# A change to a kernel

A Trainium2 kernel in raw Bass. Each change is traced through the code before it is run; then its result is given, and at the end why.

## The inputs

From the reference program:

~~~python
kernel_name = 'mk_perceiver_d1_seqx_r4_7ed362'
~~~

The reference program's inputs, by name, type and shape:

~~~text
x: float32 [1, 256, 512]
ctx_2048: float32 [1, 4096, 512]
mask_BxSx4224_bf0: bool [1, 256, 1056]
L0_xattn_wq: float32 [512, 512]
L0_xattn_wk: float32 [512, 512]
L0_xattn_wv: float32 [512, 512]
L0_xattn_wo: float32 [512, 512]
L0_attn_Wqa: float32 [512, 192]
L0_attn_g_qa: float32 [192]
L0_attn_Wqb: float32 [192, 3072]
L0_attn_Wkva: float32 [512, 192]
L0_attn_g_kva: float32 [128]
L0_attn_Wkvb: float32 [128, 4096]
L0_attn_Wo: float32 [2048, 512]
L0_ffn_router_w: float32 [512, 32]
L0_ffn_router_bias: float32 [32]
L0_ffn_w_gate: float32 [32, 512, 256]
L0_ffn_w_up: float32 [32, 512, 256]
L0_ffn_w_down: float32 [32, 256, 512]
L0_ffn_sw_gate: float32 [512, 512]
L0_ffn_sw_up: float32 [512, 512]
L0_ffn_sw_down: float32 [512, 512]
~~~

## The kernel

This version passes the check below. Parts that the changes do not touch are left out, as marked.

~~~python
from contextlib import ExitStack
import numpy as np
import concourse.bass as bass
from concourse import mybir
F32 = mybir.dt.float32
F32R = mybir.dt.float32r
ALU = mybir.AluOpType
ACT = mybir.ActivationFunctionType
AX = mybir.AxisListType.X
P = 128
T = 256
D = 512
NC = D // P
CTX = 4096
NG = CTX // 512
KEYS = CTX + T
HEADS, NOPE, ROPE, VDIM = 16, 128, 64, 128
Q_RANK, KV_RANK = 192, 128
QR2 = Q_RANK // 2
PAIRS = HEADS // 2
E, GROUPS, TOP_GROUPS, TOP, I = 32, 8, 4, 8, 256
PER = E // GROUPS
SHARED = 2
NE = E + SHARED
ROUTED_SCALE = 2.5
LN_EPS, RMS_EPS = 1e-5, 1e-6
XSCALE = 1.0 / float(np.sqrt(D))
MSCALE = float(NOPE + ROPE) ** -0.5
MASKED = -1e30
TAKEN = -3e38
T_WQ, T_WK, T_CT, T_WV, T_CN, T_WO, T_QKV, T_M = 0, 1, 2, 10, 11, 19, 20, 21
T_E = T_M + PAIRS
OFF = (0, 1280, 2304)
SLOT = 3072
X_SIZES = (1024, 1024)
Q_SIZES = (768, 768)
M_SIZES = (1024, 1024)
E_SIZES = (1280, 1024, 768)
C_ID, C_MASK, C_COS, C_SIN, C_RW, C_BIAS, C_GQ, C_GKV, C_TIE = 0, 128, 384, 640, 896, 1024, 1088, 1280, 1408
C_END = C_TIE + 2 * GROUPS * GROUPS
F01 = dict(ln1=1, s_even=2, s_new=6, pt_even=7, ot=11, ln2=12, rope=13, y=14, ln3=15, h_t=16, moe=16)
F23 = dict(q=1, s_odd=2, pt_new=6, pt_odd=7, ot=11, qkv=12, rope=13, scores=14, pt=15, ln3=30, moe=30)
F45 = dict(ln1=1, k=2, v=3, wo=4, ln2=5, c=6)
F4 = dict(q=7, o_last=15, rows=16, moe=17)
F5 = dict(k0=7, k=6, o=9, o_last=22, rows=23, moe=24)
F67 = dict(pv=1, c=2, rows=11)
F6 = dict(v=3, router=12, moe=13)
F7 = dict(rope_t=3, score=12, moe=13)
V_LN1, V_Q, V_K, V_V, V_PT, V_OT, V_LN2, V_C, V_M0 = 1, 5, 7, 9, 11, 29, 33, 37, 41
V_MLA = V_M0 + 4
PER_PAIR = 7
V_LN3 = V_MLA + (PAIRS - 1) * PER_PAIR + 4
V_H = V_LN3 + 4
class Tile:
    def __init__(self, j, s):
        self.slot = s % 2
        self.loaded = (j + (s // 2 + 1)) * 16
        self.number = j * 2 + s
    def split(self, k):
        return self.number + 1 if k < 2 else self.number + (1 - T_E)
    def free(self, k):
        return self.number - 1 if k < 2 else self.number + (-1 - T_E)
def perceiver_layer(nc, x, small, wq, wk, wv, wo, ctx_t, ctx_n, w_qkv, w_rope, w_mla, w_exp, out):
    with ExitStack() as ctx:
        def sb(name, shape, dt=F32):
            return ctx.enter_context(nc.sbuf_tensor(name, shape, dt))
        def sem(name):
            return ctx.enter_context(nc.semaphore(name))
        bank = [ctx.enter_context(nc.psum_tensor(f"bank{b}", [P, 512], F32)) for b in range(8)]
# ... lines 70 to 72 left out
        smalls = sb("smalls", [P, C_END])
# ... lines 74 to 89 left out
        sums = sb("sums", [P, 2, NG + 1])
# ... lines 91 to 101 left out
        operands = sb("operands", [P, 11776], F32R)
        def op(at, *shape):
            v = operands[:, at:at + int(np.prod(shape))]
            names = "abc"[:len(shape)]
            if len(shape) == 1:
                return v
            return v.rearrange(f"p ({' '.join(names)}) -> p {' '.join(names)}",
                               **dict(zip(names[1:], shape[1:])))
        q_hi, q_lo = op(0, NC, T), op(1024, NC, T)
        k_hi, k_lo = op(2048, NC, T), op(3072, NC, T)
        v_hi, v_lo = op(4096, 2, D), op(5120, 2, D)
        pt_hi, pt_lo = op(6144, 2, 2, 512), op(8192, 2, 2, 512)
        ot_hi, ot_lo = op(0, NC, T), op(1024, NC, T)
        qc_hi, qc_lo = op(2048, 2, T), op(2560, 2, T)
        ckr_hi, ckr_lo = op(3072, 3, T), op(3840, 3, T)
        kvc_hi, kvc_lo = ckr_hi[:, 0, :], ckr_lo[:, 0, :]
        kr_hi, kr_lo = ckr_hi[:, 1:3, :], ckr_lo[:, 1:3, :]
        mq_hi, mq_lo = op(4608, 2, T), op(5120, 2, T)
        mk_hi, mk_lo = op(5632, 2, T), op(6144, 2, T)
        qr_hi, qr_lo = op(6656, T), op(6912, T)
        mv_hi, mv_lo = op(7168, 2, 2, T), op(8192, 2, 2, T)
        mpt_hi, mpt_lo = op(9216, 2, 384), op(9984, 2, 384)
        mo_hi, mo_lo = op(10752, 2, T), op(11264, 2, T)
        h_hi, h_lo = op(0, 2, 512), op(1024, 2, 512)
        scores = sb("scores", [P, 2, KEYS])
        def row(at, n):
            return scores[:, 0, at:at + n]
        squares = row(1664, 320)
        qkv_row = row(2176, 768).rearrange("p (h n) -> p h n", h=2)
        qc_row = row(1024, 384).rearrange("p (h n) -> p h n", h=2)
        kvc_row = row(1408, 256).rearrange("p (h n) -> p h n", h=2)
        kr_cos, kr_sin = row(256, ROPE), row(320, ROPE)
        kr_row = row(384, 512).rearrange("p (h n) -> p h n", h=2)
        pair_probs = row(2176, 768).rearrange("p (h n) -> p h n", h=2)
        last_probs = row(2176, 256), row(2432, 512)
        last_pt_hi, last_pt_lo = (op(9216, 256), op(9472, 512)), (op(9984, 256), op(10240, 512))
        q_raw = scores[:, 1, 0:2048].rearrange("p (h n) -> p h n", h=2)
        q_cos = scores[:, 1, 2048:2304].rearrange("p (h n) -> p h n", h=2)
        q_sin = scores[:, 1, 2304:2560].rearrange("p (h n) -> p h n", h=2)
# ... lines 141 to 144 left out
        def route(at, n):
            return scores[:, 1, 2048 + at:2048 + at + n]
# ... lines 147 to 154 left out
        bank_full = [sem(f"bank_full{b}") for b in range(8)]
# ... lines 156 to 164 left out
        s_copied = sem("s_copied")
        s_max = sem("s_max")
        bias_ready = sem("bias_ready")
        p_ready = sem("p_ready")
        o_ready = sem("o_ready")
        res_done = sem("res_done")
        kr_zeroed = sem("kr_zeroed")
        kr_part = sem("kr_part")
        kr_done = sem("kr_done")
        rows_ready = sem("rows_ready")
        m_max_ready = sem("m_max_ready")
        m_bias_ready = sem("m_bias_ready")
        m_exp = sem("m_exp")
        m_inv_ready = sem("m_inv_ready")
        m_norm = sem("m_norm")
        rope_w_loaded = sem("rope_w_loaded")
# ... lines 181 to 186 left out
        rope_part = sem("rope_part")
# ... lines 188 to 194 left out
        stored = sem("stored")
        def split_hi(act, t, k, sizes, first=False):
            act.wait_ge((loaded_b if k else loaded_a)[t.slot], t.loaded)
            if not first:
                act.wait_ge(used[k], t.free(k))
            at, n = OFF[k], sizes[k]
            act.copy(w_hi[:, t.slot, at:at + n], raw[:, t.slot, at:at + n]).then_inc(hi_split[k], 1)
        def split_lo(eng, t, k, sizes):
            eng.wait_ge(hi_split[k], t.split(k))
            at, n = OFF[k], sizes[k]
            eng.tensor_tensor(w_lo[:, t.slot, at:at + n], raw[:, t.slot, at:at + n],
                              w_hi[:, t.slot, at:at + n].bitcast(F32), ALU.subtract) \
               .then_inc(lo_split[k], 1)
        def out_hi(act, b, full, hi, n, rows=slice(0, P), at=0, scale=1.0):
            act.wait_ge(bank_full[b], full)
            act.activation(hi, bank[b][rows, at:at + n], ACT.Copy, scale=scale).then_inc(ev_hi, 1)
        def out_lo(dve, b, number, hi, lo, n, rows=slice(0, P), at=0):
            dve.wait_ge(ev_hi, number)
            dve.tensor_tensor(lo, bank[b][rows, at:at + n], hi.bitcast(F32), ALU.subtract) \
               .then_inc(ev_lo, 1)
        def flat(v):
            return v.rearrange("p a b -> p (a b)")
        def half(h):
            return slice(h * P, h * P + P)
        def chunks(v, b, h, rows, at, n):
            return v[rows, at:at + n, half(h)], bank[b][rows, 0:n * P].rearrange("p (c n) -> p c n", c=n)
        def half_hi(act, b, full, hi, h, n, rows=slice(0, P), at=0):
            act.wait_ge(bank_full[b], full)
            to, result = chunks(hi, b, h, rows, at, n)
            act.activation(to, result, ACT.Copy).then_inc(ev_hi, 1)
        def half_lo(dve, b, number, hi, lo, h, n, rows=slice(0, P), at=0):
            dve.wait_ge(ev_hi, number)
            to, result = chunks(lo, b, h, rows, at, n)
            dve.tensor_tensor(to, result, hi[rows, at:at + n, half(h)].bitcast(F32), ALU.subtract) \
               .then_inc(ev_lo, 1)
        def tokens_hi(act, b, full, hi, h):
            for k in range(2):
                half_hi(act, b + k, full, hi, h, 2, at=2 * k)
        def tokens_lo(dve, b, number, hi, lo, h):
            for k in range(2):
                half_lo(dve, b + k, number + k, hi, lo, h, 2, at=2 * k)
        def turn_queries(eng, pair, parts):
            at = pair * P
            cos, sin = (smalls[:, c:c + 2 * P].rearrange("p (h n) -> p h n", h=2) for c in (C_COS, C_SIN))
            eng.tensor_tensor(q_cos, q_raw[:, :, at:at + P], cos, ALU.mult).then_inc(rope_part, 1)
            for a in range(2):
                to, other = a * ROPE, at + (1 - a) * ROPE
                eng.tensor_tensor(q_sin[:, :, to:to + ROPE], q_raw[:, :, other:other + ROPE],
                                  sin[:, :, to:to + ROPE], ALU.mult).then_inc(rope_part, 1)
            eng.wait_ge(rope_part, parts + 3)
            eng.tensor_tensor(q_rope, q_cos, q_sin, ALU.add).then_inc(rope_ready, 1)
        block = ctx.enter_context(nc.Block())
        @block.sync
        def _(sp):
            def load(t, src, sizes, first=False):
                for part, k, at, n in ((loaded_a, 0, 0, sizes[0]), (loaded_b, 1, sizes[0], sum(sizes[1:]))):
                    if not first:
                        sp.wait_ge(lo_split[k], t.free(k))
                    sp.dma_start(raw[:, t.slot, OFF[k]:OFF[k] + n], src[:, at:at + n]).then_inc(part[t.slot], 16)
            for h in range(2):
                sp.dma_start(res[:, h, :], x[:, h, :]).then_inc(x_loaded[h], 16)
            sp.dma_start(smalls[:, C_ID:C_MASK], small[:, C_ID:C_MASK]).then_inc(ident_loaded, 16)
            load(Tile(0, T_WQ), wq, X_SIZES, first=True)
            sp.dma_start(smalls[:, C_MASK:C_END], small[:, C_MASK:C_END]).then_inc(small_loaded, 16)
            load(Tile(0, T_WK), wk, X_SIZES, first=True)
            sp.dma_start(probs[0:QR2].rearrange("p a b c -> p (a b c)"), w_rope[0:QR2, :]).then_inc(rope_w_loaded, 16)
            with sp.Fori(0, NG // 2) as j:
                for s in range(2):
# ... lines 263 to 282 left out
        def _(pe):
            ident = smalls[:, C_ID:C_ID + P]
            def product(o, a, b, start, stop, told=None):
                ins = pe.matmul(o, a[0], b[0], start=start, stop=False)
                if told is not None:
                    ins.then_inc(told, 1)
                pe.matmul(o, a[0], b[1], start=False, stop=False)
                return pe.matmul(o, a[1], b[0], start=False, stop=stop)
            def ready(t, k):
                pe.wait_ge(lo_split[k], t.split(k))
            def wcols(t, at, n, rows=P):
                return w_hi[0:rows, t.slot, at:at + n], w_lo[0:rows, t.slot, at:at + n]
            def x_chunk(t, c, at=0, n=512):
                return wcols(t, OFF[c // 2] + (c % 2) * 512 + at, n)
            def transpose_half(src, h, b, ready_sem, count, told=None):
                pe.wait_ge(ready_sem, count)
                for c in range(NC):
                    ins = pe.transpose(bank[b + c // 2][:, (c % 2) * P:(c % 2) * P + P],
                                       src[:, h, c * P:c * P + P], ident)
                    if told is not None and c == 0:
                        ins.then_inc(told, 1)
                    if c % 2:
                        ins.then_inc(bank_full[b + c // 2], 1)
# ... lines 306 to 370 left out
            def transpose_probs(ring, exps, blocks=4, told=None):
                for h in range(2):
                    pe.wait_ge(p_ready, exps + (h + 1))
                    for k in range(blocks):
                        ins = pe.transpose(bank[2 * ring + h][:, k * P:k * P + P],
                                           probs[:, ring, h, k * P:k * P + P], ident)
                        if told is not None and h == k == 0:
                            ins.then_inc(told, 1)
                    ins.then_inc(bank_full[2 * ring + h], 1)
# ... lines 380 to 414 left out
            def transpose_q(h):
                pe.wait_ge(qc_ready, h + 1)
                for c in range(2):
                    ins = pe.transpose(bank[4 + 2 * h][0:QR2, c * P:c * P + P],
                                       qc_row[:, h, c * QR2:c * QR2 + QR2], ident)
                ins.then_inc(bank_full[4 + 2 * h], 1)
            def transpose_kv(h):
                pe.wait_ge(rows_ready, h + 1)
                pe.transpose(bank[5 + 2 * h][:, 0:P], kvc_row[:, h, :], ident)
                for d in range(2):
                    ins = pe.transpose(bank[5 + 2 * h][:, (d + 1) * P:(d + 2) * P],
                                       kr_row[:, h, d * P:d * P + P], ident)
                ins.then_inc(bank_full[5 + 2 * h], 1)
            def qkv_half(h, midway):
                t = Tile(0, T_QKV)
                for c in range(NC):
                    if c % 2 == 0:
                        pe.wait_ge(ev_lo, V_LN2 + 2 * h + c // 2)
                    if h == 0 and c % 2 == 0:
                        ready(t, c // 2)
                    ins = product(bank[2 + h][:, 0:384], (xt_hi[:, c, half(h)], xt_lo[:, c, half(h)]),
                                  wcols(t, OFF[c // 2] + (c % 2) * 384, 384), c == 0, c == NC - 1)
                    if h == 1 and c == 1:
                        ins.then_inc(used[0], 1)
                    if c == 1:
                        midway()
                ins.then_inc(bank_full[2 + h], 1)
# ... lines 442 to 455 left out
            pe.wait_ge(rope_w_lo, 2)
            pe.wait_ge(ev_lo, V_C)
            rope_queries(0, midway=lambda: transpose_q(1), told=used[1])
            transpose_kv(0)
            pe.wait_ge(ev_lo, V_C + 1)
            rope_queries(1, midway=lambda: transpose_kv(1))
            def project_pair(t, out_split):
# ... lines 463 to 477 left out
            def rope_transpose(rope, told=None):
                pe.wait_ge(rope_ready, rope)
                for h in range(2):
                    ins = pe.transpose(bank[7][:, half(h)], q_rope[:, h, :], ident)
                    if told is not None and h == 0:
                        ins.then_inc(told, 1)
                ins.then_inc(bank_full[7], 1)
            def score_pair(told=None):
                for hd in range(2):
                    for h, at, n in ((1, 0, T), (0, T, P)):
                        o = bank[2 + hd][:, at:at + n]
                        product(o, (mq_hi[:, hd, half(h)], mq_lo[:, hd, half(h)]),
                                (mk_hi[:, hd, 0:n], mk_lo[:, hd, 0:n]), True, False,
                                told if hd == 0 and h == 1 else None)
                        ins = product(o, (qr_hi[:, half(h)], qr_lo[:, half(h)]),
                                      (kr_hi[:, hd, 0:n], kr_lo[:, hd, 0:n]), False, True)
                    ins.then_inc(bank_full[2 + hd], 1)
            def transpose_pair(normed, told=None):
                for hd in range(2):
                    pe.wait_ge(m_norm, normed + 2 * (hd + 1))
                    for dst, src in ((0, T), (P, 0), (T, P)):
                        ins = pe.transpose(bank[2 + hd][:, dst:dst + P], pair_probs[:, hd, src:src + P], ident)
                        if told is not None and hd == dst == 0:
                            ins.then_inc(told, 1)
                    ins.then_inc(bank_full[2 + hd], 1)
            def values_pair(ring, number):
                for hd in range(2):
                    pe.wait_ge(ev_lo, number + hd)
                    a = slice(hd * VDIM, hd * VDIM + VDIM)
                    product(bank[5][:, hd * T:hd * T + T], (mv_hi[:, ring, 0, a], mv_lo[:, ring, 0, a]),
                            (mpt_hi[:, hd, 0:T], mpt_lo[:, hd, 0:T]), True, False)
                    ins = product(bank[5][:, hd * T + P:hd * T + T], (mv_hi[:, ring, 1, a], mv_lo[:, ring, 1, a]),
                                  (mpt_hi[:, hd, T:T + P], mpt_lo[:, hd, T:T + P]), False, True)
                ins.then_inc(bank_full[5], 1)
            def out_pair(t, first=False, last=False, halves=(0, 1)):
                ready(t, 1)
                for h in halves:
                    for hd in range(2):
                        ins = product(bank[h][:, :], (mo_hi[:, hd, half(h)], mo_lo[:, hd, half(h)]),
                                      wcols(t, OFF[1] + hd * 512, 512), first and hd == 0, last and hd == 1)
                    if last:
                        ins.then_inc(bank_full[h], 1)
                if not last and 1 in halves:
                    ins.then_inc(used[1], 1)
            def pair_step(j, s, first_out=False):
                n = j * (2 * PER_PAIR) + s * PER_PAIR
                start = isinstance(j, int) and s == 0
# ... lines 525 to 543 left out
                pair_step(j, 2)
                pair_step(j, 3)
            pair_step(0, 6)
            n = V_MLA + (PAIRS - 1) * PER_PAIR
            last = Tile(0, T_M + PAIRS - 1)
            ring = (PAIRS - 1) % 2
            def score_last(h):
                n = (h + 1) * P
                for hd in range(2):
                    o = bank[2 + h][:, hd * n:hd * n + n]
                    product(o, (mq_hi[:, hd, half(h)], mq_lo[:, hd, half(h)]),
                            (mk_hi[:, hd, 0:n], mk_lo[:, hd, 0:n]), True, False)
                    ins = product(o, (qr_hi[:, half(h)], qr_lo[:, half(h)]),
                                  (kr_hi[:, hd, 0:n], kr_lo[:, hd, 0:n]), False, True)
                ins.then_inc(bank_full[2 + h], 1)
            def transpose_last(h):
                pe.wait_ge(m_norm, 4 * (PAIRS - 1) + 2 * (h + 1))
                for k in range(2 * (h + 1)):
                    ins = pe.transpose(bank[2 + h][:, k * P:k * P + P], last_probs[h][:, k * P:k * P + P], ident)
                ins.then_inc(bank_full[2 + h], 1)
            def values_last(h):
                for hd in range(2):
                    a = slice(hd * VDIM, hd * VDIM + VDIM)
                    for key in range(h + 1):
                        p = slice((hd * (h + 1) + key) * P, (hd * (h + 1) + key + 1) * P)
                        ins = product(bank[4 + h][:, hd * P:hd * P + P],
                                      (mv_hi[:, ring, key, a], mv_lo[:, ring, key, a]),
                                      (last_pt_hi[h][:, p], last_pt_lo[h][:, p]), key == 0, key == h)
                ins.then_inc(bank_full[4 + h], 1)
            pe.wait_ge(ev_lo, n - 3)
            score_last(0)
            score_last(1)
            pe.wait_ge(ev_lo, n - 1)
            out_pair(Tile(0, T_M + PAIRS - 2), halves=(0,))
            transpose_last(0)
            out_pair(Tile(0, T_M + PAIRS - 2), halves=(1,))
            pe.wait_ge(ev_lo, n)
            values_last(0)
# ... lines 582 to 603 left out
            def transpose_hidden(s):
                pe.wait_ge(row_hidden, s + 3)
                for h in range(2):
                    for m in range(2):
                        ins = pe.transpose(bank[s][:, m * T + h * P:m * T + h * P + P],
                                           h_row[:, s, h * I + m * P:h * I + m * P + P], ident)
                ins.then_inc(bank_full[s], 1)
# ... lines 611 to 670 left out
        def _(act):
# ... lines 672 to 702 left out
            def exps(ring, at, n, sum_at):
                for h in range(2):
                    act.activation(probs[:, ring, h, 0:n], scores[:, h, at], ACT.Exp, bias=exp_bias[:, h:h + 1],
                                   scale=XSCALE, accum_out=sums[:, h, sum_at]).then_inc(p_ready, 1)
            def probs_hi(ring, full, n=512):
                for h in range(2):
                    out_hi(act, 2 * ring + h, full, pt_hi[:, ring, h, 0:n], n)
# ... lines 710 to 732 left out
            tokens_hi(act, 0, F01["ln2"], xt_hi, 0)
            split_hi(act, Tile(0, T_M), 1, M_SIZES)
            tokens_hi(act, 4, F45["ln2"], xt_hi, 1)
            def compressed_q_hi(h):
                half_hi(act, 4 + 2 * h, (F45 if h == 0 else F67)["c"], qc_hi, h, 2, rows=slice(0, QR2))
            def compressed_kv_hi(h):
                half_hi(act, 5 + 2 * h, (F45 if h == 0 else F67)["c"], ckr_hi, h, 3)
            def rope_rows(h, g):
                b = 2 * h + g
                act.wait_ge(bank_full[b], (F01 if b < 2 else F23)["rope"])
                act.copy(q_raw[:, h, g * 512:g * 512 + 512], bank[b][:, :]).then_inc(q_raw_ready, 1)
            compressed_q_hi(0)
            split_hi(act, Tile(0, T_M + 1), 0, M_SIZES)
# ... lines 746 to 752 left out
            def pair_q_hi(j, s):
                out_hi(act, 4, j * 2 + (F4["q"] + s), flat(mq_hi[:, :, :]), 512)
            def pair_k_hi(j, s):
                out_hi(act, 5, F5["k0"] if isinstance(j, int) and s == 0 else j * 4 + (F5["k"] + 2 * s),
                       flat(mk_hi[:, :, :]), 512)
            def pair_v_hi(j, s):
                out_hi(act, 6, j * 2 + (F6["v"] + s), flat(mv_hi[:, s % 2, :, :]), 512)
            def pair_exps(j, s):
                for hd in range(2):
                    act.wait_ge(m_bias_ready, j * 4 + (2 * s + hd + 1))
                    for h, at, n in ((1, 0, T), (0, T, P)):
                        k = 2 * hd + h
                        p = pair_probs[:, hd, at:at + n]
                        act.activation(p, p, ACT.Exp, bias=m_bias[:, k:k + 1], scale=q_scale[:, h:h + 1],
                                       accum_out=m_sum[:, k:k + 1]).then_inc(m_exp, 1)
            def pair_probs_hi(j, s):
                for hd in range(2):
                    out_hi(act, 2 + hd, j * 4 + (F23["pt"] + 2 * s), mpt_hi[:, hd, :], 384)
            def rope_hi(j, s):
                out_hi(act, 7, j * 2 + (F7["rope_t"] + s), qr_hi, T)
            def pair_step(j, s, sizes=M_SIZES):
                pair_exps(j, s)
                pair_q_hi(j, s + 1)
                pair_k_hi(j, s + 1)
                split_hi(act, Tile(j, T_M + s + 2), 0, sizes)
                pair_probs_hi(j, s)
                rope_hi(j, s + 1)
                pair_v_hi(j, s + 1)
                out_hi(act, 5, j * 4 + (F5["o"] + 2 * s), flat(mo_hi[:, :, :]), 512)
                split_hi(act, Tile(j, T_M + s + 1), 1, M_SIZES)
# ... lines 783 to 793 left out
            def last_exps(h):
                act.wait_ge(m_bias_ready, 2 * (PAIRS - 1) + h + 1)
                n = (h + 1) * P
                for hd in range(2):
                    k = 2 * h + hd
                    p = last_probs[h][:, hd * n:hd * n + n]
                    act.activation(p, p, ACT.Exp, bias=m_bias[:, k:k + 1], scale=q_scale[:, h:h + 1],
                                   accum_out=m_sum[:, k:k + 1]).then_inc(m_exp, 1)
            def last_probs_hi(h):
                out_hi(act, 2 + h, F23["pt"] + 2 * (PAIRS - 1), last_pt_hi[h], 256 * (h + 1))
# ... lines 804 to 815 left out
            def rows_silu(s, h):
                b = 4 + 2 * h + s
                act.wait_ge(bank_full[b], (F67 if h else F5 if s else F4)["rows"])
                act.activation(gate_act[:, s, h * I:h * I + I], bank[b][:, 0:I], ACT.Silu).then_inc(row_silu, 1)
# ... lines 820 to 851 left out
        def _(dve):
            step = [0]
            def then(ins):
                step[0] += 1
                ins.then_inc(vec, 1)
                dve.wait_ge(vec, step[0])
            def norm_stats(h, midway=None):
                then(dve.bn_stats(stat[:, h, :], res[:, h, :]))
                if midway is not None:
                    midway()
                then(dve.bn_aggr(mean_var[:, h, :], stat[:, h, :]))
                dve.tensor_scalar(var_eps[:, h:h + 1], mean_var[:, h, 1:2], LN_EPS, None, ALU.add) \
                   .then_inc(var_ready, 1)
            def normalize(h, roots):
                dve.wait_ge(rstd_ready, roots)
                dve.tensor_scalar(xn[:, h, :], res[:, h, :], mean_var[:, h, 0:1], rstd[:, h:h + 1],
                                  ALU.subtract, ALU.mult).then_inc(xn_ready, 1)
            def add_to_residual(b, full, h, number):
                dve.wait_ge(bank_full[b + h], full)
                dve.tensor_tensor(res[:, h, :], bank[b + h][:, :], res[:, h, :], ALU.add) \
                   .then_inc(res_done, 1)
                dve.wait_ge(res_done, number)
            def split_pair_lo(number, b, hi, lo):
                for k in range(2):
                    out_lo(dve, b + k, number + k, flat(hi[:, 2 * k:2 * k + 2, :]),
                           flat(lo[:, 2 * k:2 * k + 2, :]), 512)
# ... lines 878 to 914 left out
            then(dve.tensor_reduce(neg_max[:, :], row_max[:, :, :], AX, ALU.max, negate=True))
            dve.tensor_scalar(exp_bias[:, :], neg_max[:, :], XSCALE, None, ALU.mult).then_inc(bias_ready, 1)
            for k in range(2):
                split_lo(dve, Tile(0, T_CN), k, X_SIZES)
            for b in range(2):
                out_lo(dve, 4 + b, V_V + b, v_hi[:, b, :], v_lo[:, b, :], 512)
            def probs_lo(ring, number, n=512):
                for h in range(2):
                    out_lo(dve, 2 * ring + h, number + h, pt_hi[:, ring, h, 0:n], pt_lo[:, ring, h, 0:n], n)
# ... lines 924 to 931 left out
            for s in (NG - 1, NG):
                for k in range(2):
                    split_lo(dve, Tile(0, T_CN + s), k, X_SIZES)
            dve.wait_ge(p_ready, 2 * (NG + 1))
            then(dve.tensor_reduce(row_sum[:, :], sums[:, :, :], AX, ALU.add))
            then(dve.reciprocal(row_inv[:, :], row_sum[:, :]))
            dve.memset(kr_row[:, :, :], 0.0).then_inc(kr_zeroed, 1)
            def normalize_output(h):
                dve.wait_ge(bank_full[6 + h], F67["pv"])
                dve.tensor_scalar(o_row[:, h, :], bank[6 + h][:, :], row_inv[:, h:h + 1], None, ALU.mult) \
                   .then_inc(o_ready, 1)
            def center(h, midway=None):
                then(dve.bn_stats(stat[:, h, :], res[:, h, :]))
                if midway is not None:
                    midway()
                then(dve.bn_aggr(mean_var[:, h, :], stat[:, h, :]))
                dve.tensor_scalar(xn[:, h, :], res[:, h, :], mean_var[:, h, 0:1], None, ALU.subtract) \
                   .then_inc(xn_ready, 1)
                dve.tensor_scalar(var_eps[:, h:h + 1], mean_var[:, h, 1:2], LN_EPS, None, ALU.add) \
                   .then_inc(var_ready, 1)
            def gained_q(h):
                dve.wait_ge(bank_full[2 + h], F23["qkv"])
                dve.tensor_tensor(qc_row[:, h, :], bank[2 + h][:, 0:Q_RANK], smalls[:, C_GQ:C_GQ + Q_RANK],
                                  ALU.mult).then_inc(qc_ready, 1)
            def scaled_rows(h):
                dve.wait_ge(rstd_ready, 3 + h)
                dve.tensor_scalar(qkv_row[:, h, :], bank[2 + h][:, 0:384], rstd[:, h:h + 1], None, ALU.mult) \
                   .then_inc(qkv_scaled, 1)
                dve.wait_ge(qkv_scaled, h + 1)
            def mean_square(h, k):
                at, n = ((0, Q_RANK), (Q_RANK, KV_RANK))[k]
                v = qkv_row[:, h, at:at + n]
                ins = dve.tensor_tensor_reduce(squares[:, k * Q_RANK:k * Q_RANK + n], v, v, 1.0 / n, RMS_EPS, ALU.mult,
                                               ALU.add, var_eps[:, 2 + 2 * h + k:3 + 2 * h + k])
                if k == 1:
                    ins.then_inc(var_ready, 1)
            def halves_of(v):
                return v.rearrange("p (a n) -> p a n", a=2)
            def rope_keys(h):
                raw_k = halves_of(qkv_row[:, h, Q_RANK + KV_RANK:384])
                cos, sin = (halves_of(smalls[:, at + h * P:at + (h + 1) * P]) for at in (C_COS, C_SIN))
                dve.tensor_tensor(halves_of(kr_cos), raw_k, cos[:, :, 0:R2], ALU.mult).then_inc(kr_part, 1)
                for a in range(2):
                    dve.tensor_tensor(kr_sin[:, a * R2:a * R2 + R2], raw_k[:, 1 - a, :], sin[:, a, 0:R2], ALU.mult) \
                       .then_inc(kr_part, 1)
                dve.wait_ge(kr_part, 3 * h + 3)
                for hd in range(2):
                    dve.tensor_tensor(halves_of(kr_row[:, h, hd * P:hd * P + P])[:, :, hd * R2:hd * R2 + R2],
                                      halves_of(kr_cos), halves_of(kr_sin), ALU.add).then_inc(kr_done, 1)
            def kv_rows(h):
                dve.wait_ge(rstd_ready, 5 + h)
                dve.wait_ge(kr_done, 2 * h + 2)
                dve.scalar_tensor_tensor(out=kvc_row[:, h, :], in0=qkv_row[:, h, Q_RANK:Q_RANK + KV_RANK],
                                         scalar=rstd[:, 3 + 2 * h:4 + 2 * h], in1=smalls[:, C_GKV:C_GKV + KV_RANK],
                                         op0=ALU.mult, op1=ALU.mult).then_inc(rows_ready, 1)
            def query_scales():
                roots = rstd[:, 2:6].rearrange("p (h k) -> p h k", k=2)[:, :, 0]
                then(dve.tensor_tensor(q_root[:, :], roots, rstd[:, 0:2], ALU.mult))
                dve.tensor_scalar(q_neg[:, :], q_root[:, :], -MSCALE, None, ALU.mult).then_inc(q_scale_ready, 1)
                dve.tensor_scalar(q_scale[:, :], q_root[:, :], MSCALE, None, ALU.mult).then_inc(q_scale_ready, 1)
                dve.wait_ge(q_scale_ready, 2)
            def compressed_q_lo(h):
                half_lo(dve, 4 + 2 * h, V_C + h, qc_hi, qc_lo, h, 2, rows=slice(0, QR2))
            def compressed_kv_lo(h):
                half_lo(dve, 5 + 2 * h, V_C + 2 + h, ckr_hi, ckr_lo, h, 3)
            R2 = ROPE // 2
            normalize_output(0)
            tokens_lo(dve, 0, V_OT, ot_hi, ot_lo, 0)
            normalize_output(1)
            split_lo(dve, Tile(0, T_QKV), 0, Q_SIZES)
            tokens_lo(dve, 2, V_OT + 2, ot_hi, ot_lo, 1)
# ... lines 1003 to 1011 left out
            compressed_q_lo(0)
            mean_square(0, 1)
            gained_q(1)
            scaled_rows(1)
            mean_square(1, 0)
            mean_square(1, 1)
            dve.wait_ge(kr_zeroed, 1)
            rope_keys(0)
            kv_rows(0)
            compressed_q_lo(1)
            rope_keys(1)
            kv_rows(1)
            compressed_kv_lo(0)
# ... lines 1025 to 1028 left out
            query_scales()
            def masked_max(b, at, n, to, k):
                dve.tensor_tensor_reduce(to, bank[b][:, at:at + n], smalls[:, C_MASK + T - n:C_MASK + T], 1.0, TAKEN,
                                         ALU.add, ALU.max, m_max[:, k:k + 1]).then_inc(m_max_ready, 1)
            def head_bias(j, s, hd):
                dve.wait_ge(bank_full[2 + hd], j * 4 + (F23["scores"] + 2 * s))
                for h, at, n in ((1, 0, T), (0, T, P)):
                    masked_max(2 + hd, at, n, pair_probs[:, hd, at:at + n], 2 * hd + h)
                dve.wait_ge(m_max_ready, j * 8 + (4 * s + 2 * hd + 2))
                k = slice(2 * hd, 2 * hd + 2)
                dve.tensor_tensor(m_bias[:, k], m_max[:, k], q_neg[:, :], ALU.mult).then_inc(m_bias_ready, 1)
            def head_normalize(j, s, hd):
                dve.wait_ge(m_exp, j * 8 + (4 * s + 2 * hd + 2))
                k = slice(2 * hd, 2 * hd + 2)
                dve.reciprocal(m_inv[:, k], m_sum[:, k]).then_inc(m_inv_ready, 1)
                dve.wait_ge(m_inv_ready, j * 4 + (2 * s + hd + 1))
                for h, at, n in ((1, 0, T), (0, T, P)):
                    v = pair_probs[:, hd, at:at + n]
                    dve.tensor_scalar(v, v, m_inv[:, 2 * hd + h:2 * hd + h + 1], None, ALU.mult).then_inc(m_norm, 1)
            def pair_out_lo(n):
                out_lo(dve, 5, n, flat(mo_hi[:, :, :]), flat(mo_lo[:, :, :]), 512)
            def pair_qk_lo(n):
                out_lo(dve, 4, n, flat(mq_hi[:, :, :]), flat(mq_lo[:, :, :]), 512)
                out_lo(dve, 5, n + 1, flat(mk_hi[:, :, :]), flat(mk_lo[:, :, :]), 512)
            def pair_probs_lo(n):
                for hd in range(2):
                    out_lo(dve, 2 + hd, n + hd, mpt_hi[:, hd, :], mpt_lo[:, hd, :], 384)
# ... lines 1056 to 1078 left out
            def last_bias(h):
                dve.wait_ge(bank_full[2 + h], F23["scores"] + 2 * (PAIRS - 1))
                n = (h + 1) * P
                for hd in range(2):
                    masked_max(2 + h, hd * n, n, last_probs[h][:, hd * n:hd * n + n], 2 * h + hd)
                dve.wait_ge(m_max_ready, 4 * (PAIRS - 1) + 2 * (h + 1))
                k = slice(2 * h, 2 * h + 2)
                dve.tensor_scalar(m_bias[:, k], m_max[:, k], q_neg[:, h:h + 1], None, ALU.mult) \
                   .then_inc(m_bias_ready, 1)
            def last_normalize(h):
                dve.wait_ge(m_exp, 4 * (PAIRS - 1) + 2 * (h + 1))
                k = slice(2 * h, 2 * h + 2)
                dve.reciprocal(m_inv[:, k], m_sum[:, k]).then_inc(m_inv_ready, 1)
                dve.wait_ge(m_inv_ready, 2 * (PAIRS - 1) + h + 1)
                n = (h + 1) * P
                for hd in range(2):
                    v = last_probs[h][:, hd * n:hd * n + n]
                    dve.tensor_scalar(v, v, m_inv[:, 2 * h + hd:2 * h + hd + 1], None, ALU.mult) \
                       .then_inc(m_norm, 1)
            def last_probs_lo(h):
                out_lo(dve, 2 + h, n + 2 * h, last_pt_hi[h], last_pt_lo[h], 256 * (h + 1))
# ... lines 1100 to 1122 left out
            def rows_hidden(s, h):
                dve.wait_ge(row_silu, 2 * h + s + 1)
                b = 4 + 2 * h + s
                dve.tensor_tensor(h_row[:, s, h * I:h * I + I], bank[b][:, I:2 * I], gate_act[:, s, h * I:h * I + I],
                                  ALU.mult).then_inc(row_hidden, 1)
# ... lines 1128 to 1144 left out
            def pairs_of(v):
                g = v.rearrange("p (g n) -> p g n", n=PER)
                return g[:, :, 0:2], g[:, :, 2:4]
            def by2(v):
                return v[:, 0:32].rearrange("p (g n) -> p g n", n=2)
            def expert_add(j, s):
                for h in range(2):
                    b = 4 + 2 * (s % 2) + h
                    first = {4: F4, 5: F5, 6: F6, 7: F7}[b]["moe"]
                    dve.wait_ge(bank_full[b], j + (first + s // 2))
                    dve.wait_ge(res_done, j * 4 + (3 + 2 * s + h))
                    w = weights[:, h, bass.ds(j * 2 + s, 1)]
                    dve.scalar_tensor_tensor(out=res[:, h, :], in0=bank[b][:, :], scalar=w, in1=res[:, h, :],
                                             op0=ALU.mult, op1=ALU.add).then_inc(res_done, 1)
# ... lines 1159 to 1179 left out
            def cubed(v):
                return v.rearrange("p (h i k) -> p h i k", h=2, i=GROUPS)
# ... lines 1182 to 1202 left out
            def expert_hidden(j, s):
                dve.wait_ge(silu_ready, j * 2 + (s - 1))
                up = 2 * (s % 2) + 1
                dve.wait_ge(bank_full[up], j + ((F01 if s % 2 == 0 else F23)["moe"] + s // 2))
                dve.tensor_tensor(h_row[:, s % 2, :], bank[up][:, :], gate_act[:, s % 2, :], ALU.mult) \
                   .then_inc(h_ready, 1)
                dve.wait_ge(ev_hi, j * 2 + (V_H + s))
                dve.tensor_tensor(h_lo[:, s % 2, :], h_row[:, s % 2, :], h_hi[:, s % 2, :].bitcast(F32),
                                  ALU.subtract).then_inc(ev_lo, 1)
# ... lines 1212 to 1226 left out
            def root(n, at, cols):
                pool.wait_ge(var_ready, n)
                pool.tensor_tensor(rstd[:, at:at + cols], var_eps[:, at:at + cols], power[:, at:at + cols],
                                   ALU.pow).then_inc(rstd_ready, 1)
# ... lines 1231 to 1242 left out
def _rope_tables():
    half = np.arange(0, ROPE, 2, dtype=np.float32) / np.float32(ROPE)
    inv = (np.float32(1.0) / np.power(np.float32(10000.0), half)).astype(np.float32)
    ang = np.arange(T, dtype=np.float32)[:, None] * inv[None, :]
    ang = np.concatenate([ang, ang], axis=-1).astype(np.float32)
    sign = np.where(np.arange(ROPE) < ROPE // 2, np.float32(-1), np.float32(1))
    return np.cos(ang), np.sin(ang) * sign
def _chunked(w):
    return np.ascontiguousarray(w.reshape(NC, P, -1).transpose(1, 0, 2).reshape(P, -1))
def kernel(**inputs):
# ... lines 1253 to 1255 left out
    rows = a["x"][0].reshape(2, P, D).transpose(1, 0, 2)
    small = np.zeros((P, C_END), np.float32)
    small[:, C_ID:C_ID + P] = np.eye(P, dtype=np.float32)
    small[:, C_MASK + P:C_MASK + T] = np.triu(np.full((P, P), MASKED, np.float32), 1)
    cos, sin = _rope_tables()
    for at, table in ((C_COS, cos), (C_SIN, sin)):
        table = np.repeat(table.reshape(2, P, 2, 1, ROPE // 2), 2, axis=3)
        small[:, at:at + 2 * P] = table.reshape(2, P, P).transpose(1, 0, 2).reshape(P, 2 * P)
    small[:, C_RW:C_RW + NC * E] = _chunked(a["L0_ffn_router_w"])
    small[:, C_BIAS:C_BIAS + 64] = np.tile(a["L0_ffn_router_bias"], 2)[None, :]
    small[:, C_GQ:C_GQ + Q_RANK] = a["L0_attn_g_qa"][None, :]
    small[:, C_GKV:C_GKV + KV_RANK] = a["L0_attn_g_kva"][None, :]
    tie = np.tril(np.ones((GROUPS, GROUPS), np.float32), -1)
    small[:, C_TIE:C_END] = np.tile(tie.reshape(-1), 2)[None, :]
# ... lines 1270 to 1273 left out
    wqb = a["L0_attn_Wqb"].reshape(2, QR2, PAIRS, 2, NOPE + ROPE)
# ... lines 1275 to 1279 left out
            w = wqb[c, :, i]
            w_mla[i, 0:QR2, c * 256:c * 256 + 256] = w[:, :, 0:NOPE].reshape(QR2, 256)
        w_mla[i, :, 512:768] = wkvb[:, i, :, 0:NOPE].reshape(P, 256)
        w_mla[i, :, 768:1024] = wkvb[:, i, :, NOPE:].reshape(P, 256)
        w_mla[i, :, 1024:2048] = wout[i].transpose(1, 0, 2).reshape(P, 1024)
    w_rope = np.zeros((P, 2, 2, 512), np.float32)
    turned = wqb[:, :, :, :, NOPE:].reshape(2, QR2, PAIRS, 2, 2, ROPE // 2).transpose(0, 1, 2, 4, 3, 5)
    w_rope[0:QR2] = turned.reshape(2, QR2, 2, 512).transpose(1, 2, 0, 3)
    def halves(w, axis):
        return np.stack(np.split(w, 2, axis=axis))
    gate = np.concatenate([halves(a["L0_ffn_sw_gate"], 1), a["L0_ffn_w_gate"]])
    up = np.concatenate([halves(a["L0_ffn_sw_up"], 1), a["L0_ffn_w_up"]])
    down = np.concatenate([halves(a["L0_ffn_sw_down"], 0), a["L0_ffn_w_down"]])
# ... lines 1293 to 1303 left out
    args = [nc.dram_tensor(k, v.shape, F32, kind="ExternalInput").ap() for k, v in arrays.items()]
    args.append(nc.dram_tensor("out_dram", (P, 2, D), F32, kind="ExternalOutput").ap())
# ... lines 1306 to 1309 left out
~~~

## The check

Each version is built for the chip and then run in the instruction-level simulator with its race detector on. The run must end, and the outputs must be finite and agree with the reference within bounds. A version can fail by a data race, a semaphore race, a deadlock, NaN or inf, wrong values, a read of memory that it has not written, or a refusal by the build. The simulator fills memory that was never written with NaN and refuses most reads of bytes that still belong to an earlier tile.

## Change 1, to the kernel above

~~~diff
--- before.py
+++ after.py
@@ -113,9 +113,9 @@
         pt_hi, pt_lo = op(6144, 2, 2, 512), op(8192, 2, 2, 512)
         ot_hi, ot_lo = op(0, NC, T), op(1024, NC, T)
         qc_hi, qc_lo = op(2048, 2, T), op(2560, 2, T)
-        ckr_hi, ckr_lo = op(3072, 3, T), op(3840, 3, T)
+        ckr_hi, ckr_lo = op(3072, 2, T), op(3840, 2, T)
         kvc_hi, kvc_lo = ckr_hi[:, 0, :], ckr_lo[:, 0, :]
-        kr_hi, kr_lo = ckr_hi[:, 1:3, :], ckr_lo[:, 1:3, :]
+        kr_hi, kr_lo = ckr_hi[:, 1, :], ckr_lo[:, 1, :]
         mq_hi, mq_lo = op(4608, 2, T), op(5120, 2, T)
         mk_hi, mk_lo = op(5632, 2, T), op(6144, 2, T)
         qr_hi, qr_lo = op(6656, T), op(6912, T)
@@ -131,7 +131,7 @@
         qc_row = row(1024, 384).rearrange("p (h n) -> p h n", h=2)
         kvc_row = row(1408, 256).rearrange("p (h n) -> p h n", h=2)
         kr_cos, kr_sin = row(256, ROPE), row(320, ROPE)
-        kr_row = row(384, 512).rearrange("p (h n) -> p h n", h=2)
+        kr_row = row(384, 256).rearrange("p (h n) -> p h n", h=2)
         pair_probs = row(2176, 768).rearrange("p (h n) -> p h n", h=2)
         last_probs = row(2176, 256), row(2432, 512)
         last_pt_hi, last_pt_lo = (op(9216, 256), op(9472, 512)), (op(9984, 256), op(10240, 512))
@@ -168,9 +168,9 @@
         p_ready = sem("p_ready")
         o_ready = sem("o_ready")
         res_done = sem("res_done")
-        kr_zeroed = sem("kr_zeroed")
         kr_part = sem("kr_part")
         kr_done = sem("kr_done")
+        last_rope = sem("last_rope")
         rows_ready = sem("rows_ready")
         m_max_ready = sem("m_max_ready")
         m_bias_ready = sem("m_bias_ready")
@@ -233,14 +233,15 @@
         def tokens_lo(dve, b, number, hi, lo, h):
             for k in range(2):
                 half_lo(dve, b + k, number + k, hi, lo, h, 2, at=2 * k)
+        def by_head(v):
+            return v.rearrange("p h (d a n) -> p h d a n", d=2, a=2)
         def turn_queries(eng, pair, parts):
             at = pair * P
             cos, sin = (smalls[:, c:c + 2 * P].rearrange("p (h n) -> p h n", h=2) for c in (C_COS, C_SIN))
             eng.tensor_tensor(q_cos, q_raw[:, :, at:at + P], cos, ALU.mult).then_inc(rope_part, 1)
             for a in range(2):
-                to, other = a * ROPE, at + (1 - a) * ROPE
-                eng.tensor_tensor(q_sin[:, :, to:to + ROPE], q_raw[:, :, other:other + ROPE],
-                                  sin[:, :, to:to + ROPE], ALU.mult).then_inc(rope_part, 1)
+                eng.tensor_tensor(by_head(q_sin)[:, :, :, a, :], by_head(q_raw[:, :, at:at + P])[:, :, :, 1 - a, :],
+                                  by_head(sin)[:, :, :, a, :], ALU.mult).then_inc(rope_part, 1)
             eng.wait_ge(rope_part, parts + 3)
             eng.tensor_tensor(q_rope, q_cos, q_sin, ALU.add).then_inc(rope_ready, 1)
         block = ctx.enter_context(nc.Block())
@@ -288,6 +289,10 @@
                     ins.then_inc(told, 1)
                 pe.matmul(o, a[0], b[1], start=False, stop=False)
                 return pe.matmul(o, a[1], b[0], start=False, stop=stop)
+            def added(o, a, b, start, stop):
+                pe.matmul(o, a[0], b[0], start=start, stop=False, skip_group_check=True)
+                pe.matmul(o, a[0], b[1], start=False, stop=False, skip_group_check=True)
+                return pe.matmul(o, a[1], b[0], start=False, stop=stop, skip_group_check=True)
             def ready(t, k):
                 pe.wait_ge(lo_split[k], t.split(k))
             def wcols(t, at, n, rows=P):
@@ -421,9 +426,7 @@
             def transpose_kv(h):
                 pe.wait_ge(rows_ready, h + 1)
                 pe.transpose(bank[5 + 2 * h][:, 0:P], kvc_row[:, h, :], ident)
-                for d in range(2):
-                    ins = pe.transpose(bank[5 + 2 * h][:, (d + 1) * P:(d + 2) * P],
-                                       kr_row[:, h, d * P:d * P + P], ident)
+                ins = pe.transpose(bank[5 + 2 * h][:, P:2 * P], kr_row[:, h, :], ident)
                 ins.then_inc(bank_full[5 + 2 * h], 1)
             def qkv_half(h, midway):
                 t = Tile(0, T_QKV)
@@ -482,15 +485,23 @@
                     if told is not None and h == 0:
                         ins.then_inc(told, 1)
                 ins.then_inc(bank_full[7], 1)
+            def rope_scores(parts, n, first, told=None):
+                for a, b in ((qr_hi, kr_hi), (qr_hi, kr_lo), (qr_lo, kr_hi)):
+                    for hd, h, o in parts:
+                        rows = slice(hd * ROPE, hd * ROPE + ROPE)
+                        ins = pe.matmul(o, a[rows, half(h)], b[rows, 0:n],
+                                        start=first and a is qr_hi and b is kr_hi, stop=False, skip_group_check=True)
+                        if told is not None:
+                            ins.then_inc(told, 1)
+                            told = None
             def score_pair(told=None):
+                for h, at, n in ((1, 0, T), (0, T, P)):
+                    rope_scores([(hd, h, bank[2 + hd][:, at:at + n]) for hd in range(2)], n, h == 1,
+                                told if h == 1 else None)
                 for hd in range(2):
                     for h, at, n in ((1, 0, T), (0, T, P)):
-                        o = bank[2 + hd][:, at:at + n]
-                        product(o, (mq_hi[:, hd, half(h)], mq_lo[:, hd, half(h)]),
-                                (mk_hi[:, hd, 0:n], mk_lo[:, hd, 0:n]), True, False,
-                                told if hd == 0 and h == 1 else None)
-                        ins = product(o, (qr_hi[:, half(h)], qr_lo[:, half(h)]),
-                                      (kr_hi[:, hd, 0:n], kr_lo[:, hd, 0:n]), False, True)
+                        ins = added(bank[2 + hd][:, at:at + n], (mq_hi[:, hd, half(h)], mq_lo[:, hd, half(h)]),
+                                    (mk_hi[:, hd, 0:n], mk_lo[:, hd, 0:n]), False, h == 0)
                     ins.then_inc(bank_full[2 + hd], 1)
             def transpose_pair(normed, told=None):
                 for hd in range(2):
@@ -547,15 +558,29 @@
             n = V_MLA + (PAIRS - 1) * PER_PAIR
             last = Tile(0, T_M + PAIRS - 1)
             ring = (PAIRS - 1) % 2
-            def score_last(h):
-                n = (h + 1) * P
-                for hd in range(2):
-                    o = bank[2 + h][:, hd * n:hd * n + n]
-                    product(o, (mq_hi[:, hd, half(h)], mq_lo[:, hd, half(h)]),
-                            (mk_hi[:, hd, 0:n], mk_lo[:, hd, 0:n]), True, False)
-                    ins = product(o, (qr_hi[:, half(h)], qr_lo[:, half(h)]),
-                                  (kr_hi[:, hd, 0:n], kr_lo[:, hd, 0:n]), False, True)
-                ins.then_inc(bank_full[2 + h], 1)
+            def score_last():
+                def to(hd, h):
+                    n = (h + 1) * P
+                    return bank[2 + h][:, hd * n:hd * n + n]
+                def latent(hd, h, start, stop):
+                    n = (h + 1) * P
+                    return added(to(hd, h), (mq_hi[:, hd, half(h)], mq_lo[:, hd, half(h)]),
+                                 (mk_hi[:, hd, 0:n], mk_lo[:, hd, 0:n]), start, stop)
+                for h in range(2):
+                    latent(0, h, True, False)
+                for d in range(2):
+                    for a, b in ((qr_hi, kr_hi), (qr_hi, kr_lo), (qr_lo, kr_hi)):
+                        for hd in range(2):
+                            h = hd ^ d
+                            rows = slice(hd * ROPE, hd * ROPE + ROPE)
+                            ins = pe.matmul(to(hd, h), a[rows, half(h)], b[rows, 0:(h + 1) * P], start=False,
+                                            stop=d == hd == 1 and a is qr_lo, skip_group_check=True)
+                    if d == 0:
+                        ins.then_inc(last_rope, 1)
+                        latent(1, 0, False, False)
+                        pe.wait_ge(last_rope, 1)
+                ins.then_inc(bank_full[2], 1)
+                latent(1, 1, False, True).then_inc(bank_full[3], 1)
             def transpose_last(h):
                 pe.wait_ge(m_norm, 4 * (PAIRS - 1) + 2 * (h + 1))
                 for k in range(2 * (h + 1)):
@@ -571,8 +596,7 @@
                                       (last_pt_hi[h][:, p], last_pt_lo[h][:, p]), key == 0, key == h)
                 ins.then_inc(bank_full[4 + h], 1)
             pe.wait_ge(ev_lo, n - 3)
-            score_last(0)
-            score_last(1)
+            score_last()
             pe.wait_ge(ev_lo, n - 1)
             out_pair(Tile(0, T_M + PAIRS - 2), halves=(0,))
             transpose_last(0)
@@ -736,7 +760,7 @@
             def compressed_q_hi(h):
                 half_hi(act, 4 + 2 * h, (F45 if h == 0 else F67)["c"], qc_hi, h, 2, rows=slice(0, QR2))
             def compressed_kv_hi(h):
-                half_hi(act, 5 + 2 * h, (F45 if h == 0 else F67)["c"], ckr_hi, h, 3)
+                half_hi(act, 5 + 2 * h, (F45 if h == 0 else F67)["c"], ckr_hi, h, 2)
             def rope_rows(h, g):
                 b = 2 * h + g
                 act.wait_ge(bank_full[b], (F01 if b < 2 else F23)["rope"])
@@ -935,7 +959,6 @@
             dve.wait_ge(p_ready, 2 * (NG + 1))
             then(dve.tensor_reduce(row_sum[:, :], sums[:, :, :], AX, ALU.add))
             then(dve.reciprocal(row_inv[:, :], row_sum[:, :]))
-            dve.memset(kr_row[:, :, :], 0.0).then_inc(kr_zeroed, 1)
             def normalize_output(h):
                 dve.wait_ge(bank_full[6 + h], F67["pv"])
                 dve.tensor_scalar(o_row[:, h, :], bank[6 + h][:, :], row_inv[:, h:h + 1], None, ALU.mult) \
@@ -965,22 +988,22 @@
                                                ALU.add, var_eps[:, 2 + 2 * h + k:3 + 2 * h + k])
                 if k == 1:
                     ins.then_inc(var_ready, 1)
-            def halves_of(v):
-                return v.rearrange("p (a n) -> p a n", a=2)
             def rope_keys(h):
-                raw_k = halves_of(qkv_row[:, h, Q_RANK + KV_RANK:384])
-                cos, sin = (halves_of(smalls[:, at + h * P:at + (h + 1) * P]) for at in (C_COS, C_SIN))
-                dve.tensor_tensor(halves_of(kr_cos), raw_k, cos[:, :, 0:R2], ALU.mult).then_inc(kr_part, 1)
+                raw_k = qkv_row[:, h, Q_RANK + KV_RANK:384]
+                cos, sin = (smalls[:, at + h * P:at + h * P + ROPE] for at in (C_COS, C_SIN))
+                dve.tensor_tensor(kr_cos, raw_k, cos, ALU.mult).then_inc(kr_part, 1)
                 for a in range(2):
-                    dve.tensor_tensor(kr_sin[:, a * R2:a * R2 + R2], raw_k[:, 1 - a, :], sin[:, a, 0:R2], ALU.mult) \
+                    to, other = a * R2, (1 - a) * R2
+                    dve.tensor_tensor(kr_sin[:, to:to + R2], raw_k[:, other:other + R2], sin[:, to:to + R2], ALU.mult) \
                        .then_inc(kr_part, 1)
                 dve.wait_ge(kr_part, 3 * h + 3)
-                for hd in range(2):
-                    dve.tensor_tensor(halves_of(kr_row[:, h, hd * P:hd * P + P])[:, :, hd * R2:hd * R2 + R2],
-                                      halves_of(kr_cos), halves_of(kr_sin), ALU.add).then_inc(kr_done, 1)
+                both = [P, 2, ROPE]
+                dve.tensor_tensor(kr_row[:, h, :].rearrange("p (d n) -> p d n", d=2),
+                                  kr_cos.unsqueeze(1).broadcast_to(both), kr_sin.unsqueeze(1).broadcast_to(both),
+                                  ALU.add).then_inc(kr_done, 1)
             def kv_rows(h):
                 dve.wait_ge(rstd_ready, 5 + h)
-                dve.wait_ge(kr_done, 2 * h + 2)
+                dve.wait_ge(kr_done, h + 1)
                 dve.scalar_tensor_tensor(out=kvc_row[:, h, :], in0=qkv_row[:, h, Q_RANK:Q_RANK + KV_RANK],
                                          scalar=rstd[:, 3 + 2 * h:4 + 2 * h], in1=smalls[:, C_GKV:C_GKV + KV_RANK],
                                          op0=ALU.mult, op1=ALU.mult).then_inc(rows_ready, 1)
@@ -993,7 +1016,7 @@
             def compressed_q_lo(h):
                 half_lo(dve, 4 + 2 * h, V_C + h, qc_hi, qc_lo, h, 2, rows=slice(0, QR2))
             def compressed_kv_lo(h):
-                half_lo(dve, 5 + 2 * h, V_C + 2 + h, ckr_hi, ckr_lo, h, 3)
+                half_lo(dve, 5 + 2 * h, V_C + 2 + h, ckr_hi, ckr_lo, h, 2)
             R2 = ROPE // 2
             normalize_output(0)
             tokens_lo(dve, 0, V_OT, ot_hi, ot_lo, 0)
@@ -1015,7 +1038,6 @@
             scaled_rows(1)
             mean_square(1, 0)
             mean_square(1, 1)
-            dve.wait_ge(kr_zeroed, 1)
             rope_keys(0)
             kv_rows(0)
             compressed_q_lo(1)
@@ -1259,7 +1281,7 @@
     small[:, C_MASK + P:C_MASK + T] = np.triu(np.full((P, P), MASKED, np.float32), 1)
     cos, sin = _rope_tables()
     for at, table in ((C_COS, cos), (C_SIN, sin)):
-        table = np.repeat(table.reshape(2, P, 2, 1, ROPE // 2), 2, axis=3)
+        table = np.tile(table, 2)
         small[:, at:at + 2 * P] = table.reshape(2, P, P).transpose(1, 0, 2).reshape(P, 2 * P)
     small[:, C_RW:C_RW + NC * E] = _chunked(a["L0_ffn_router_w"])
     small[:, C_BIAS:C_BIAS + 64] = np.tile(a["L0_ffn_router_bias"], 2)[None, :]
@@ -1283,7 +1305,7 @@
         w_mla[i, :, 768:1024] = wkvb[:, i, :, NOPE:].reshape(P, 256)
         w_mla[i, :, 1024:2048] = wout[i].transpose(1, 0, 2).reshape(P, 1024)
     w_rope = np.zeros((P, 2, 2, 512), np.float32)
-    turned = wqb[:, :, :, :, NOPE:].reshape(2, QR2, PAIRS, 2, 2, ROPE // 2).transpose(0, 1, 2, 4, 3, 5)
+    turned = wqb[:, :, :, :, NOPE:]
     w_rope[0:QR2] = turned.reshape(2, QR2, 2, 512).transpose(1, 2, 0, 3)
     def halves(w, axis):
         return np.stack(np.split(w, 2, axis=axis))
~~~

### Trace

1. Inventory, in diff order.
- `ckr_hi/lo`: three planes to two; `kr_hi/lo` become `[P, T]`.
- `kr_row`: 512 columns to 256, [384, 640) of `scores[:, 0]`.
- Semaphores: `kr_zeroed` out, `last_rope` in.
- `turn_queries`: half swap per head through `by_head`.
- PE: `added`; `transpose_kv` makes one rope transpose; `rope_scores` with 64-row operands; `score_pair` does rope first, banks 2 and 3; `score_last` rewritten, one call.
- ACT and DVE: `compressed_kv_hi/lo` take n=2. DVE: memset and its wait removed; `rope_keys` rewritten; `kr_done` counted once per h.
- Host: cos/sin tiled; `w_rope` unpermuted.

2. Layout of queries. `wqb[:, :, :, :, NOPE:]` is (2, 96, 8, 2, 64). Its `reshape(2, QR2, 2, 512)` holds 8·2·64 = 1024 = 2·512 values per row, so column pair·128 + hd·64 + n. With `at = pair * P`, a pair's slice is [head 0: 64][head 1: 64]. `by_head` splits 128 into d=2, a=2, n=32. For a=0 the output's first 32 take the other 32 times `sin[..., 0, :]`, which carries sign -1: correct rotation. `np.tile(table, 2)` turns (256, 64) into (256, 128), and `reshape(2, P, P)` fits. The operands have 3 free dims, (h 2, d 2, n 32); for `q_raw` the steps are 1024, 64, 1. The widest pattern matches the three-dim tensor form of tensor_tensor. `at` is only a slice start, as it was. The three `rope_part` increments per call still meet `parts + 3`.

3. Layout of keys. `raw_k` is [P, 64], cos is `smalls[:, at + h*P : +64]`, the first copy of row half h. `kr_sin[to]` takes `raw_k[other]` times `sin[to]`: same rotation. The add writes `kr_row[:, h, :]` seen as [P, 2, 64] from inputs repeated with step 0; only sources repeat, so every output element is named once. All 128 columns are written. Does anything still need zeros? `transpose_kv` reads `kr_row[:, h, :]`, 128 columns, all written, so the memset had no remaining reader. After transposition, partitions 0-63 and 64-127 each hold the key's rope, and `qr` partitions 0-63 are head 0 and 64-127 head 1. `rows = hd*64 .. +64` pairs them properly.

4. Waits lost with the memset. `kr_zeroed` showed only that DVE work up to the memset had finished. The scores bytes it touched were already behind `p_ready >= 2*(NG+1)`, which is before `row_sum` and stays. `rope_keys(0)` writes `kr_cos` later on the same path. Its inputs in `qkv_row` are covered by `qkv_scaled` waits of 1 and 2. No protection vanished that the remaining waits do not give.

5. `kr_done`. h=0: one increment, wait for 1; h=1: total 2, wait for 2. `rope_keys(1)` overwrites `kr_cos` after `kv_rows(0)` waited on the add that read it. The kvc instruction increments `rows_ready` after that wait, so `transpose_kv(h)` sees both parts. `kr_part` waits are 3 and 6, with three increments each.

6. Evacuation. Bank 5 or 7 gets columns [0, 128) and [128, 256). `half_hi(..., 3→2)` reads `bank[..., 0:256]`: exactly those. `ckr_hi` ends at 3584, `ckr_lo` spans 3840 to 4352; no overlap with `mq_hi` at 4608. `kr_hi[rows, 0:n]` is two-dimensional and agrees with its new shape.

7. Are the moved rope operands ready? `score_pair` had and has no internal wait, so whatever preceded it covered `qr` as well as `mq`. For the last pair n = 45 + 49 = 94. ACT's step emits q, k, two probs, rope, v, out, so rope of pair 7 is number 91 = n - 3. The printed `pe.wait_ge(ev_lo, n - 3)` covers it. The waits in PE's `pair_step` are left out; their position outside `score_pair` is enough here.

8. Accumulation bits in `score_pair`. h=1 first: the qr_hi·kr_hi matmul has start=True for bank 2, then bank 3; each clears its own whole bank. Others have start=False. The h=0 group on [256, 384) has first=False: the bits are clear, so its first matmul overwrites and the next two add. Then `added(..., False, ...)` adds the latent part to all columns. No second start clears a partial sum. The h=1 region gets no stop of its own; the Trainium skill's PSUM page says `last_mm` has no observable effect on hardware.

9. Bits in `score_last`. `latent(0, 0, True)` clears bank 2, `latent(0, 1, True)` bank 3. d=0: head 0 adds to bank 2 [0,128); head 1 overwrites bank 3 [256,512), bits clear. `latent(1, 0)` overwrites bank 2 [128,256). d=1: head 0 adds to bank 3 [0,256), head 1 adds to bank 2 [128,256). `latent(1,1)` adds to bank 3 [256,512). Each of the four regions receives three rope and three latent matmuls.

10. Row tiles on one bank. The PSUM page warns that two TensorE writes from different row tiles of one tiling mode into one bank and quadrant collide. In `score_pair`, rows 0-63 write only bank 2 and rows 64-127 only bank 3, for both h. The later latent matmuls use all rows, so they need the same array rows as the half tiles.
In `score_last` the banks swap between d=0 and d=1: bank 2 from rows 0-63 to rows 64-127, bank 3 the reverse. The last d=0 matmul increments `last_rope`, and PE waits for 1 before d=1. Matmuls complete in program order, so the earlier d=0 write to bank 2 is done too. What of `latent(1, 0)`, issued before that wait and not covered by it? It occupies all 128 rows and writes bank 2; the following rows-64-127 matmul on bank 2 shares rows with it. It is not an independent disjoint row tile. The same holds for d=1's half tiles before `latent(1,1)`.

11. Readers. `bank_full[2]` rides on the last d=1 matmul, which writes bank 2; only bank 3 is written afterwards. `bank_full[3]` rides on `latent(1,1)`. Each gets one increment, as before. `last_bias(h)` waits on them. In `score_pair`, the bank 2 increment follows its last latent matmul and rope on bank 3 is long issued; DVE reads bank 2 while PE writes bank 3 only.

12. `told` is on the first rope matmul of h=1, head 0, and cleared after one use: one increment per call. In-order completion makes it report earlier PE reads, even though a half-row matmul may overlap in time. The identity tests `a is qr_hi and b is kr_hi` hold, since the tuples carry the same objects.

13. Operand legality. Start partitions 0 and 64 with K=64 are allowed row positions; output starts at partition 0, at most 256 fp32 columns, inside one bank. The semaphore total is unchanged. Left-out parts of `project_pair`, `rope_queries` and `pair_step` cannot be checked for other uses of changed names.

14. Forecast. No printed fault was found. The riskiest access is the bank swap between row tiles in `score_last`; `pe.wait_ge(last_rope, 1)` closes it. The remaining risk is how the check judges full-row beside half-row writes, and unclosed groups under `skip_group_check`. The version is expected to pass.

Verdict before the run: it passes the check (chance of passing: 80 in 100).

### Result

The version passed the check. It also gave the right result on a Trainium2 chip.

## Why change 1 passed

A near version failed with a data race:

~~~text
PsumBankConflict: PSUM bank conflict (core 0): PE WRITE(bank3) and the earlier PE WRITE(bank3) both use PSUM bank 3, partitions 0-31, and nothing orders them: the earlier instruction is PE instruction #1298 and engine PE is only synchronized with PE instructions through #1268. PSUM collision: two Tensor Engine matmuls from different row tiles (stationary operands at SBUF partitions 64 and 0, tiling mode 64x128) write the same PSUM bank quadrant (partitions 0-127 and 0-127) without ordering. The PE array runs different row tiles of one tiling mode concurrently; on trn2 this is NRT error 1004 (PSUM_COLLISION) at 4 or more fp32 columns per matmul and silently wrong sums at 1-2 columns.
[cut]
~~~

From that version to this one:

~~~diff
--- before.py
+++ after.py
@@ -171,4 +171,5 @@
         kr_part = sem("kr_part")
         kr_done = sem("kr_done")
+        last_rope = sem("last_rope")
         rows_ready = sem("rows_ready")
         m_max_ready = sem("m_max_ready")
@@ -576,5 +577,7 @@
                                             stop=d == hd == 1 and a is qr_lo, skip_group_check=True)
                     if d == 0:
+                        ins.then_inc(last_rope, 1)
                         latent(1, 0, False, False)
+                        pe.wait_ge(last_rope, 1)
                 ins.then_inc(bank_full[2], 1)
                 latent(1, 1, False, True).then_inc(bank_full[3], 1)
~~~

The riskiest place is `score_last`. Its half-row matmuls come from two row tiles, partitions 0-63 and 64-127, and `h = hd ^ d` swaps their banks between the rounds. At d=0, rows 64-127 write bank 3; at d=1, rows 0-63 write bank 3. Bank 2 goes the other way.

The PSUM page states the rule, and the message repeats it: two TensorE writes from different row tiles of one tiling mode into one bank and quadrant collide unless software orders them. Here `ins.then_inc(last_rope, 1)` sits on the last d=0 matmul and `pe.wait_ge(last_rope, 1)` stands before d=1. Matmuls complete in program order, so that count covers the whole first round.

The near version lacks exactly the semaphore, the increment and the wait. Its message names bank 3, stationary operands at partitions 64 and 0, and mode 64x128. The earlier write, #1298, is likely a d=0 head-1 matmul, and the later one likely the first d=1 head-0 matmul. `latent(1, 0, False, False)` lay between the rounds there too and did not order them for the checker.

`score_pair` needs no such wait between its half tiles: `bank[2 + hd]` gives each row tile its own bank for both h.

The trace in hindsight. Step 10 decided it: it found the bank swap and the wait that closes it. Steps 8 and 9 recount correctly: one start per bank, and three rope plus three latent matmuls in each of the four regions of `score_last`. Step 7's 94 and 91 hold.



Step 10's argument that a full-row matmul beside a half-row one is safe because they share rows is an inference; the message speaks only of tiles of one mode. Step 7 rests in part on waits in PE's left-out `pair_step`. The pass settles the doubts about `skip_group_check` and mixed tile sizes for the checker, and the correct chip result shows no harm in that run.

To carry over. When full-row matmuls are replaced by half-row ones at partitions 0 and 64, list which bank each row tile writes over time, and where a bank passes from one tile to the other, look for a semaphore wait on the earlier tile's matmul or a later matmul, or for an explicit drain.
